# A change to a kernel

A Trainium2 kernel in Tile for eight cores. Each change is traced through the code before it is run; then its result is given, and at the end why.

## The reference

~~~python
import numpy as np
import jax
import jax.numpy as jnp
def _softmax(x, axis=-1):
    return jax.nn.softmax(x, axis=axis)
def _gelu(x):
    return jax.nn.gelu(x, approximate=True)
def _silu(x):
    return jax.nn.silu(x)
def _sigmoid(x):
    return jax.nn.sigmoid(x)
def _layernorm(x, axis=-1, eps=1e-05):
    m = jnp.mean(x, axis=axis, keepdims=True)
    v = jnp.var(x, axis=axis, keepdims=True)
    return (x - m) / jnp.sqrt(v + eps)
def _scatter_add(tgt, idx, src, axis=0):
    return tgt.at[idx].add(src)
def _segment_sum(src, seg, n):
    return jax.ops.segment_sum(src, seg, n)
kernel_name = 'mk_macaron_d1_jaxref_r4_72aa84'
def setup_float32(seed: int=0):
    np.random.seed(seed)
    _w = jnp.asarray
    def _L0_attn_setup():
        import jax, jax.numpy as jnp
        import numpy as np
        B, S, D = (2, 512, 512)
        N_HEADS, N_KV_HEADS = (16, 4)
        HEAD_DIM = D // N_HEADS
        def _apply_rope(xh, positions):
            Dh = xh.shape[-1]
            half = Dh // 2
            freqs = 1.0 / 10000.0 ** (jnp.arange(half, dtype=jnp.float32) / half)
            angles = positions[:, None].astype(jnp.float32) * freqs[None, :]
            cos, sin = (jnp.cos(angles), jnp.sin(angles))
            xp = xh.reshape(*xh.shape[:-1], half, 2)
            x0, x1 = (xp[..., 0], xp[..., 1])
            r0 = x0 * cos - x1 * sin
            r1 = x0 * sin + x1 * cos
            return jnp.stack([r0, r1], axis=-1).reshape(xh.shape)
        key = jax.random.key(0)
        ks = jax.random.split(key, 5)
        x = jax.random.normal(ks[0], (B, S, D), dtype=jnp.float32)
        W_q = jax.random.normal(ks[1], (D, D), dtype=jnp.float32) * 0.02
        W_k = jax.random.normal(ks[2], (D, N_KV_HEADS * HEAD_DIM), dtype=jnp.float32) * 0.02
        W_v = jax.random.normal(ks[3], (D, N_KV_HEADS * HEAD_DIM), dtype=jnp.float32) * 0.02
        W_o = jax.random.normal(ks[4], (D, D), dtype=jnp.float32) * 0.02
        return {'x': x, 'W_q': W_q, 'W_k': W_k, 'W_v': W_v, 'W_o': W_o}
    _L0_attn_in = _L0_attn_setup()
    def _L0_ffn_setup():
        import jax, jax.numpy as jnp
        import numpy as np
        def _sparsify_2to4(h):
            B, S, I = h.shape
            g = h.reshape(B, S, I // 4, 4)
            a = jnp.abs(g)
            _, idx = jax.lax.top_k(a, 2)
            pos = jnp.arange(4)
            mask = (pos == idx[..., 0:1]) | (pos == idx[..., 1:2])
            return (g * mask.astype(g.dtype)).reshape(B, S, I)
        key = jax.random.key(0)
        k1, k2, k3, k4 = jax.random.split(key, 4)
        B, S, H, I = (4, 512, 512, 2048)
        x = jax.random.normal(k1, (B, S, H), dtype=jnp.float32)
        w_gate = jax.random.normal(k2, (H, I), dtype=jnp.float32) / np.sqrt(H)
        w_up = jax.random.normal(k3, (H, I), dtype=jnp.float32) / np.sqrt(H)
        w_down = jax.random.normal(k4, (I, H), dtype=jnp.float32) / np.sqrt(I)
        return {'x': x, 'w_gate': w_gate, 'w_up': w_up, 'w_down': w_down}
    _L0_ffn_in = _L0_ffn_setup()
    _d = {'L0_attn_x': _L0_attn_in['x'], 'L0_attn_W_q': _L0_attn_in['W_q'], 'L0_attn_W_k': _L0_attn_in['W_k'], 'L0_attn_W_v': _L0_attn_in['W_v'], 'L0_attn_W_o': _L0_attn_in['W_o'], 'L0_ffn_w_gate': _L0_ffn_in['w_gate'], 'L0_ffn_w_up': _L0_ffn_in['w_up'], 'L0_ffn_w_down': _L0_ffn_in['w_down']}
    _x0 = _d['L0_attn_x']
    _d['L0_attn_x'] = jax.random.normal(jax.random.fold_in(jax.random.key(0), 1), (8, 512, 512), dtype=_x0.dtype)
    del _x0
    return _d
def reference_float32(L0_attn_x, L0_attn_W_q, L0_attn_W_k, L0_attn_W_v, L0_attn_W_o, L0_ffn_w_gate, L0_ffn_w_up, L0_ffn_w_down):
    def _L0_attn_ref(x, W_q, W_k, W_v, W_o):
        import jax, jax.numpy as jnp
        import numpy as np
        B, S, D = (2, 512, 512)
        N_HEADS, N_KV_HEADS = (16, 4)
        HEAD_DIM = D // N_HEADS
        def _apply_rope(xh, positions):
            Dh = xh.shape[-1]
            half = Dh // 2
            freqs = 1.0 / 10000.0 ** (jnp.arange(half, dtype=jnp.float32) / half)
            angles = positions[:, None].astype(jnp.float32) * freqs[None, :]
            cos, sin = (jnp.cos(angles), jnp.sin(angles))
            xp = xh.reshape(*xh.shape[:-1], half, 2)
            x0, x1 = (xp[..., 0], xp[..., 1])
            r0 = x0 * cos - x1 * sin
            r1 = x0 * sin + x1 * cos
            return jnp.stack([r0, r1], axis=-1).reshape(xh.shape)
        b, s, d = x.shape
        positions = jnp.arange(s)
        rep = N_HEADS // N_KV_HEADS
        Q = (x @ W_q).reshape(b, s, N_HEADS, HEAD_DIM).transpose(0, 2, 1, 3)
        K = (x @ W_k).reshape(b, s, N_KV_HEADS, HEAD_DIM).transpose(0, 2, 1, 3)
        V = (x @ W_v).reshape(b, s, N_KV_HEADS, HEAD_DIM).transpose(0, 2, 1, 3)
        Qr = _apply_rope(Q, positions)
        K_rep = jnp.tile(K, (1, rep, 1, 1))
        V_rep = jnp.tile(V, (1, rep, 1, 1))
        Kr = _apply_rope(K_rep, positions)
        scores = jnp.einsum('bhqd,bhkd->bhqk', Qr, Kr) / HEAD_DIM ** 0.5
        weights = jax.nn.softmax(scores, axis=-1)
        out = jnp.einsum('bhqk,bhkd->bhqd', weights, V_rep)
        out = out.transpose(0, 2, 1, 3).reshape(b, s, d)
        return out @ W_o
    def _L0_ffn_ref(x, w_gate, w_up, w_down):
        import jax, jax.numpy as jnp
        import numpy as np
        def _sparsify_2to4(h):
            B, S, I = h.shape
            g = h.reshape(B, S, I // 4, 4)
            a = jnp.abs(g)
            _, idx = jax.lax.top_k(a, 2)
            pos = jnp.arange(4)
            mask = (pos == idx[..., 0:1]) | (pos == idx[..., 1:2])
            return (g * mask.astype(g.dtype)).reshape(B, S, I)
        h = jax.nn.silu(jnp.einsum('bsh,hi->bsi', x, w_gate)) * jnp.einsum('bsh,hi->bsi', x, w_up)
        h_sparse = _sparsify_2to4(h)
        return jnp.einsum('bsi,ih->bsh', h_sparse, w_down)
    x = L0_attn_x
    x = x + 0.5 * _L0_ffn_ref(_layernorm(x, axis=-1), L0_ffn_w_gate, L0_ffn_w_up, L0_ffn_w_down)
    x = x + _L0_attn_ref(_layernorm(x, axis=-1), L0_attn_W_q, L0_attn_W_k, L0_attn_W_v, L0_attn_W_o)
    x = x + 0.5 * _L0_ffn_ref(_layernorm(x, axis=-1), L0_ffn_w_gate, L0_ffn_w_up, L0_ffn_w_down)
    return x
_drawn_inputs = setup_float32
def setup_float32(seed=0):
    import zlib
    import numpy as np
    out = dict(_drawn_inputs(seed))
    spreads = {}
    factors = {'L0_attn_W_q': 8.0, 'L0_attn_W_k': 8.0, 'L0_attn_W_v': 5.002, 'L0_attn_W_o': 5.093}
    for name, (base, spread) in spreads.items():
        noise = np.random.default_rng([zlib.crc32(name.encode()), seed]).standard_normal(out[name].shape)
        drawn = base * np.exp(spread * noise) if base else spread * noise
        out[name] = jnp.asarray(drawn.astype(out[name].dtype))
    for name, factor in factors.items():
        out[name] = (out[name] * factor).astype(out[name].dtype)
    return out
def setup_inputs():
    return {k: jnp.asarray(v).astype(jnp.bfloat16) for k, v in setup_float32(0).items()}
def reference(**inputs):
    out = reference_float32(**{k: v.astype(jnp.float32) for k, v in inputs.items()})
    return jax.tree.map(lambda v: v.astype(jnp.bfloat16), out)
~~~

## The kernel

This version passes the check below.

~~~python
import numpy as np
import concourse.bass as bass
from concourse import mybir
BF = mybir.dt.bfloat16
F16 = mybir.dt.float16
F32 = mybir.dt.float32
I16 = mybir.dt.int16
U16 = mybir.dt.uint16
Alu = mybir.AluOpType
Act = mybir.ActivationFunctionType
AX = mybir.AxisListType.X
D, S, I = 512, 512, 2048
EPS = 1e-5
def input_shard_spec():
    return {"L0_attn_x": (("core_a", "core_b", "hbm"), None, None)}
def _tables():
    half = 16
    freqs = 1.0 / 10000.0 ** (np.arange(half, dtype=np.float32) / half)
    ang = np.arange(S, dtype=np.float32)[:, None] * freqs[None, :]
    cos, sin = np.cos(ang).astype(np.float32), np.sin(ang).astype(np.float32)
    c = np.zeros((32, S), np.float32)
    s = np.zeros((32, S), np.float32)
    c[0::2], c[1::2] = cos.T, cos.T
    s[0::2], s[1::2] = -sin.T, sin.T
    swap = np.zeros((128, 128), np.float32)
    for i in range(128):
        swap[i, i ^ 1] = 1.0
    r = np.float32(32.0 ** -0.25)
    return np.tile(c, (4, 1)) * r, np.tile(s, (4, 1)) * r, swap, np.eye(128, dtype=np.float32)
def kernel(tc, ins, outs):
    nc = tc.nc
    x_in = ins["L0_attn_x"]
    out = outs[0]
    V, A, G, PE = nc.vector, nc.scalar, nc.gpsimd, nc.tensor
    const = tc.sbuf_pool(name="const", bufs=1)
    work = tc.sbuf_pool(name="work", bufs=2)
    psum = tc.psum_pool(name="psum", bufs=1)
    with const as cp, work as wp, psum as pp:
        head = tc.manual_schedule()
        head.__enter__()
        xb = [cp.tile([128, D], BF, name=f"xb{t}") for t in range(4)]
        xr = x_in[0].rearrange("(t p) d -> t p d", p=128)
        ctab, stab, swapm, eye = _tables()
        ident = cp.tile([128, 128], F16, name="ident")
        swp = cp.tile([128, 128], F16, name="swp")
        cos_t = cp.tile([128, S], F16, name="cos_t")
        sin_t = cp.tile([128, S], F16, name="sin_t")
        wg = [cp.tile([128, 4, 512], BF, name=f"wg{b}") for b in range(4)]
        wu = [cp.tile([128, 4, 512], BF, name=f"wu{b}") for b in range(4)]
        wd = [cp.tile([128, 4, 512], BF, name=f"wd{b}") for b in range(4)]
        wq = cp.tile([128, 4, 512], BF, name="wq")
        wk = cp.tile([128, 4, 128], BF, name="wk")
        wv = cp.tile([128, 4, 128], BF, name="wv")
        wo = cp.tile([128, 4, 512], BF, name="wo")
        gr = ins["L0_ffn_w_gate"].rearrange("(k p) i -> p k i", p=128)
        ur = ins["L0_ffn_w_up"].rearrange("(k p) i -> p k i", p=128)
        dr = ins["L0_ffn_w_down"].rearrange("(b p j) h -> b p j h", p=128, j=4)
        def ld_g(e, b):
            e.dma_start(out=wg[b][:], in_=gr[:, :, b * 512:(b + 1) * 512])
        def ld_u(e, b):
            e.dma_start(out=wu[b][:], in_=ur[:, :, b * 512:(b + 1) * 512])
        def ld_d(e, b):
            e.dma_start(out=wd[b][:], in_=dr[b])
        def ld_w(e, dst, name):
            e.dma_start(out=dst[:], in_=ins[name].rearrange("(k p) i -> p k i", p=128))
        sy, sc = nc.sync, nc.scalar
        sy.dma_start(out=xb[0][:], in_=xr[0])
        sc.dma_start(out=xb[1][:], in_=xr[1])
        G.dma_start(out=ident[:], in_=nc.inline_tensor(eye, name="eye_c")[:, :])
        ld_g(sy, 0)
        ld_u(sc, 0)
        sy.dma_start(out=xb[2][:], in_=xr[2])
        sy.dma_start(out=xb[3][:], in_=xr[3])
        ld_g(sy, 1)
        ld_u(sy, 1)
        ld_d(sy, 0)
        ld_g(sy, 2)
        ld_u(sy, 2)
        ld_d(sy, 1)
        ld_g(sy, 3)
        ld_u(sy, 3)
        ld_d(sy, 2)
        ld_d(sy, 3)
        ld_w(sy, wk, "L0_attn_W_k")
        ld_w(sy, wq, "L0_attn_W_q")
        ld_w(sy, wv, "L0_attn_W_v")
        ld_w(sy, wo, "L0_attn_W_o")
        G.dma_start(out=swp[:], in_=nc.inline_tensor(swapm, name="swap_c")[:, :])
        G.dma_start(out=cos_t[:], in_=nc.inline_tensor(ctab, name="cos_c")[:, :])
        G.dma_start(out=sin_t[:], in_=nc.inline_tensor(stab, name="sin_c")[:, :])
        two_eye = cp.tile([128, 128], BF, name="two_eye")
        G.dma_start(out=two_eye[:], in_=nc.inline_tensor(2.0 * eye, name="eye2_c")[:, :])
        nhalf = cp.tile([128, 1], F32, name="nhalf")
        G.memset(nhalf[:], -0.5)
        warm = cp.tile([128, 1], F32, name="warm")
        A.activation(warm[:], nhalf[:], Act.Silu)
        vv = cp.tile([128, 4, 4, 33], F16, name="vv")
        turn = [0]
        def bank(tag="sa"):
            return pp.tile([128, 512], F32, name="sa", tag="sa", bufs=6)
        def bank2():
            turn[0] = (turn[0] + 1) % 3
            tag = "sb" if turn[0] == 0 else "sa"
            return [bank(tag), bank(tag)]
        def acc_tile(i, shape):
            return pp.tile(shape, F32, name=f"acc{i}", tag=f"acc{i}", bufs=1)
        def ln_stats(src):
            st = wp.tile([128, 6], F32, name="bnst", tag="bnst", bufs=3)
            V.bn_stats(st[:], src)
            return src, st
        def ln_rstd(sv, eps=EPS):
            src, st = sv
            mv = wp.tile([128, 2], F32, name="bnmv", tag="bnmv", bufs=3)
            rs = wp.tile([128, 2], F32, name="bnrs", tag="bnrs", bufs=3)
            V.bn_aggr(mv[:], st[:])
            V.tensor_scalar(rs[:, 0:1], mv[:, 1:2], eps, None, Alu.add)
            G.tensor_tensor(rs[:, 1:2], rs[:, 0:1], nhalf[:], Alu.pow)
            return src, mv, rs
        def ln_norm(sv):
            src, mv, rs = sv
            xn = wp.tile([128, D], F16, name="xn", tag="xn", bufs=3)
            V.tensor_scalar(xn[:], src, mv[:, 0:1], rs[:, 1:2], Alu.subtract, Alu.mult)
            return xn
        def ln_a(*srcs, eps=EPS):
            st = [ln_stats(x)[1] for x in srcs]
            mv = wp.tile([128, 2, 2], F32, name="bnmv2", tag="bnmv2", bufs=2)
            rs = wp.tile([128, 2, 2], F32, name="bnrs2", tag="bnrs2", bufs=2)
            for i in range(2):
                V.bn_aggr(mv[:, i, :], st[i][:])
            V.tensor_scalar(rs[:, 0, :], mv[:, :, 1], eps, None, Alu.add)
            G.tensor_tensor(rs[:, 1, :], rs[:, 0, :], nhalf[:].to_broadcast([128, 2]), Alu.pow)
            return [ln_norm((x, mv[:, i, :], rs[:, :, i])) for i, x in enumerate(srcs)]
        def t_tile(tag="sa"):
            return pp.tile([128, 4, 128], F16, name="tp", tag="sa" if tag == "sb" else tag, bufs=1 if tag == "acc0" else 6)
        def ln_b(xn, dstT, t, tag="sa"):
            tp = t_tile(tag)
            for k in range(4):
                PE.transpose(tp[:, k, :], xn[:, k * 128:(k + 1) * 128], ident[:])
            A.copy(dstT[:, :, t * 128:(t + 1) * 128], tp[:])
        class Ffn:
            def __init__(self, xT, c0, n, tanh=False):
                self.xT, self.c0, self.n, self.tanh = xT, c0, n, tanh
                self.s, self.hs = {}, {}
            def mm(self, ps, w, b, j0, js):
                n = self.n
                lw = w[b][:].rearrange("p k (c j) -> p k j c", j=4)
                for j in js:
                    for k in range(4):
                        PE.matmul(ps[:, j * n:(j + 1) * n], lhsT=lw[:, k, j0 + j, :],
                                  rhs=self.xT[:, k, self.c0:self.c0 + n], start=(k == 0), stop=(k == 3))
            def gu(self, b):
                n, J = self.n, 512 // self.n
                s16 = wp.tile([128, 4, n], F16, name="s16", tag="s16", bufs=3)
                u16 = wp.tile([128, 4, n], F16, name="u16", tag="u16", bufs=2)
                for j0 in range(0, 4, J):
                    gp, up = bank2()
                    self.mm(gp, wg, b, j0, range(J))
                    A.activation(s16[:, j0:j0 + J, :], gp[:].rearrange("p (j n) -> p j n", j=J), Act.Silu)
                    self.mm(up, wu, b, j0, range(J))
                    A.copy(u16[:, j0:j0 + J, :], up[:].rearrange("p (j n) -> p j n", j=J))
                self.s[b] = s16, u16
            def gu_steps(self, b):
                n = self.n
                if self.tanh:
                    if b % 2 == 0:
                        self.pair = wp.tile([128, 4, 2 * n], F16, name="s16", tag="s16", bufs=3)
                        self.s[b] = self.pair, None
                    s16 = self.pair[:, :, n * (b % 2):n * (b % 2 + 1)]
                    u16 = wp.tile([128, 4, n], F16, name="u16", tag="u16", bufs=2)
                else:
                    s16 = wp.tile([128, 4, n], F16, name="s16", tag="s16", bufs=3)
                    u16 = wp.tile([128, 4, n], F16, name="u16", tag="u16", bufs=2)
                    self.s[b] = s16, u16
                gp = bank("sb")
                gv = gp[:].rearrange("p (j n) -> p j n", j=4)
                self.mm(gp, wg, b, 0, (0, 1))
                yield 1
                self.mm(gp, wg, b, 0, (2, 3))
                if self.tanh:
                    t16 = wp.tile([128, 4, n], F16, name="t16", tag="t16", bufs=1)
                    g16 = wp.tile([128, 4, n], F16, name="g16", tag="g16", bufs=1)
                    self.t16 = t16
                    A.activation(t16[:], gv, Act.Tanh, scale=0.5)
                    A.copy(g16[:], gv)
                    V.tensor_scalar(t16[:], t16[:], 1.0, None, Alu.add)
                    G.tensor_tensor(t16[:], t16[:], g16[:], Alu.mult)
                else:
                    A.activation(s16[:], gv, Act.Silu)
                yield 1
                up = bank("sb")
                self.mm(up, wu, b, 0, (0, 1))
                yield 1
                self.mm(up, wu, b, 0, (2, 3))
                A.copy(u16[:], up[:].rearrange("p (j n) -> p j n", j=4))
                if self.tanh:
                    G.tensor_tensor(s16, t16[:], u16[:], Alu.mult)
                yield 1
            def sp(self, b, hmul=None):
                for _ in self.sp_steps(b, hmul):
                    pass
            def sp_steps(self, b, hmul=None):
                s16, u16 = self.s.pop(b)
                n = 2 * self.n if self.tanh else self.n
                if self.tanh:
                    h = s16
                else:
                    h = wp.tile([128, 4, n], F16, name="h", tag="h", bufs=2)
                    V.tensor_tensor(h[:], s16[:], u16[:], Alu.mult)
                ab = wp.tile([128, 7, n], F16, name="ab", tag="ab", bufs=2)
                if self.tanh:
                    yield 1
                V.tensor_single_scalar(ab[:, 0:4, :].bitcast(U16), h[:].bitcast(U16), 0x7FFF, Alu.bitwise_and)
                V.tensor_scalar(ab[:, 4:7, :].bitcast(I16), ab[:, 0:3, :].bitcast(I16), 1, None, Alu.add)
                yield 1
                mx = wp.tile([128, 2, 2, n], F16, name="mx", tag="mx", bufs=1)
                V.tensor_tensor(mx[:, 0], ab[:, 2:5:2, :], ab[:, 3:6:2, :], Alu.max)
                V.tensor_tensor(mx[:, 1], ab[:, 2:5:2, :], ab[:, 3:6:2, :], Alu.min)
                yield 1
                th = wp.tile([128, 2, 2, n], F16, name="th", tag="th", bufs=1)
                a0 = ab[:, 1:5, :]
                pr = bass.AP(a0.tensor, a0.offset, [list(a0.ap[0]), [2 * n, 2], [3 * n, 2], [1, n]])
                def bc(i):
                    return mx[:, i].unsqueeze(2).to_broadcast([128, 2, 2, n])
                V.tensor_tensor(th[:], pr, bc(0), Alu.min)
                yield 1
                V.tensor_tensor(th[:], th[:], bc(1), Alu.max)
                if self.tanh:
                    yield 1
                mk = wp.tile([128, 4, n], F16, name="mk", tag="mk", bufs=2)
                V.tensor_tensor(mk[:], ab[:, 0:4, :], th[:].rearrange("p a b n -> p (a b) n"), Alu.is_ge)
                hs = wp.tile([128, 4, n], F16, name="hs", tag="hs", bufs=4)
                if self.tanh:
                    for i in range(2):
                        c = slice(i * self.n, i * self.n + self.n)
                        G.tensor_tensor(hs[:, :, c], mk[:, :, c], h[:, :, c], Alu.mult)
                        self.hs[b + i] = hs[:, :, c]
                else:
                    (hmul or G).tensor_tensor(hs[:], mk[:], h[:], Alu.mult)
                    self.hs[b] = hs
                yield 1
            def dn(self, b, accs, res=None):
                hs = self.hs.pop(b)
                for tt, acc in enumerate(accs):
                    if b == 0 and res is not None:
                        PE.matmul(acc[:], lhsT=two_eye[:], rhs=res[tt][:], start=True, stop=False)
                    for j in range(4):
                        PE.matmul(acc[:], lhsT=hs[:, j, tt * 128:(tt + 1) * 128], rhs=wd[b][:, j, :],
                                  start=(b == 0 and j == 0 and res is None), stop=(b == 3 and j == 3))
        x1 = [cp.tile([128, D], F16, name=f"x1_{t}") for t in range(4)]
        x2 = [cp.tile([128, D], F32, name=f"x2_{t}") for t in range(4)]
        xT1 = cp.tile([128, 4, S], F16, name="xT1")
        xT2 = cp.tile([128, 4, S], F16, name="xT2")
        xT3 = xT1
        qT = [cp.tile([128, S], F16, name=f"qT{m}") for m in range(4)]
        kz = [cp.tile([128, S], F16, name=f"kz{g}") for g in range(4)]
        def proj_mm(lw, c0):
            ps = bank()
            for k in range(4):
                PE.matmul(ps[:, 0:256], lhsT=lw(k), rhs=xT2[:, k, c0:c0 + 256], start=(k == 0), stop=(k == 3))
            return ps
        def q_cp(ps, dst, c0):
            q16 = wp.tile([128, 256], F16, name="q16", tag="q16", bufs=8)
            A.copy(q16[:], ps[:, 0:256])
            return q16, dst, c0
        def rope_proj(dst, lw, c0):
            return q_cp(proj_mm(lw, c0), dst, c0)
        def q_mm(half, m):
            return proj_mm(lambda k: wq[:, k, m * 128:(m + 1) * 128], half * 256)
        def rope_fin(st):
            for _ in rope_steps(st):
                pass
        def rope_steps(st, dv=False):
            q16, dst, c0 = st
            n = 256
            ps = bank()
            PE.matmul(ps[:, 0:n], lhsT=swp[:], rhs=q16[:], start=True, stop=True)
            yield 1
            yield 1
            t1 = wp.tile([128, n], F16, name="t1", tag="t1", bufs=2)
            t2 = wp.tile([128, n], F16, name="t2", tag="t2", bufs=2)
            G.tensor_tensor(t1[:], q16[:], cos_t[:, c0:c0 + n], Alu.mult)
            if dst is None and c0 > 0:
                V.tensor_tensor(t2[:], ps[:, 0:n], sin_t[:, c0:c0 + n], Alu.mult)
                for g in range(4):
                    r = slice(32 * g, 32 * g + 32)
                    V.tensor_tensor(kz[g][r, c0:c0 + n], t1[r, :], t2[r, :], Alu.add)
                return
            if dv:
                V.tensor_tensor(t2[:], ps[:, 0:n], sin_t[:, c0:c0 + n], Alu.mult)
            else:
                A.copy(t2[:], ps[:, 0:n])
                G.tensor_tensor(t2[:], t2[:], sin_t[:, c0:c0 + n], Alu.mult)
            if dst is None:
                G.tensor_tensor(t2[:], t2[:], t1[:], Alu.add)
                for g in range(4):
                    r = slice(32 * g, 32 * g + 32)
                    A.copy(kz[g][r, c0:c0 + n], t2[r, :])
            else:
                G.tensor_tensor(dst[:, c0:c0 + n], t1[:], t2[:], Alu.add)
        def k_proj(half):
            return rope_proj(None, lambda k: wk[:, k, :], half * 256)
        def q_proj(half, m):
            return rope_proj(qT[m], lambda k: wq[:, k, m * 128:(m + 1) * 128], half * 256)
        def k_tile(t):
            ps = bank()
            for k in range(4):
                PE.matmul(ps[:, 0:128], lhsT=wk[:, k, :], rhs=xT2[:, k, t * 128:(t + 1) * 128], start=(k == 0), stop=(k == 3))
            q16 = wp.tile([128, 128], F16, name="k16", tag="k16", bufs=2)
            A.copy(q16[:], ps[:, 0:128])
            return q16, slice(t * 128, (t + 1) * 128)
        def k_fin(ks):
            t1 = wp.tile([128, 256], F16, name="kt1", tag="kt1", bufs=1)
            t2 = wp.tile([128, 256], F16, name="kt2", tag="kt2", bufs=1)
            for i, (q16, c) in enumerate(ks):
                ps = bank()
                PE.matmul(ps[:, 0:128], lhsT=swp[:], rhs=q16[:], start=True, stop=True)
                d = slice(128 * i, 128 * i + 128)
                V.tensor_tensor(t1[:, d], q16[:], cos_t[:, c], Alu.mult)
                V.tensor_tensor(t2[:, d], ps[:, 0:128], sin_t[:, c], Alu.mult)
            for g in range(4):
                r = slice(32 * g, 32 * g + 32)
                V.tensor_tensor(kz[g][r, 256:512], t1[r, :], t2[r, :], Alu.add)
        def v_proj(t):
            ps = bank()
            for k in range(4):
                PE.matmul(ps[:, 0:128], lhsT=xT2[:, k, t * 128:(t + 1) * 128], rhs=wv[:, k, :], start=(k == 0), stop=(k == 3))
            A.copy(vv[:, t, :, 0:32], ps[:, 0:128].rearrange("p (g d) -> p g d", g=4))
        def two():
            return [acc_tile(i, [128, 512]) for i in range(2)]
        def emit1(t0, acc):
            for i in range(2):
                V.scalar_tensor_tensor(x1[t0 + i][:], acc[i][:], 0.5, xb[t0 + i][:], Alu.mult, Alu.add)
            return ln_a(x1[t0][:], x1[t0 + 1][:])
        fa, fb = Ffn(xT1, 0, 256), Ffn(xT1, 256, 256)
        xn = ln_a(xb[0][:], xb[1][:])
        for t in range(2):
            ln_b(xn[t], xT1, t)
        fa.gu(0)
        xn = ln_a(xb[2][:], xb[3][:])
        for g in range(4):
            G.memset(kz[g][:], 0.0)
        G.memset(vv[:], 1.0)
        head.__exit__(None, None, None)
        fa.sp(0)
        for t in range(2):
            ln_b(xn[t], xT1, 2 + t)
        fa.gu(1)
        fa.sp(1)
        fa.gu(2)
        acc = two()
        fa.dn(0, acc)
        fa.sp(2)
        fa.gu(3)
        fa.dn(1, acc)
        fa.sp(3)
        fb.gu(0)
        fa.dn(2, acc)
        fb.sp(0)
        fb.gu(1)
        fa.dn(3, acc)
        xn = emit1(0, acc)
        fb.sp(1)
        fb.gu(2)
        acc = two()
        fb.dn(0, acc, xb[2:4])
        fb.sp(2)
        fb.gu(3)
        A.activation(warm[:], fb.s[3][0][:, 3, 255:256], Act.Exp)
        fb.dn(1, acc)
        for t in range(2):
            ln_b(xn[t], xT2, t)
        fb.sp(3, V)
        kp = k_proj(0)
        qp = [q_proj(0, m) for m in range(2)]
        fb.dn(2, acc)
        rope_fin(kp)
        v_proj(0)
        v_proj(1)
        with tc.manual_schedule(engines={mybir.EngineType.DVE, mybir.EngineType.Pool, mybir.EngineType.PE, mybir.EngineType.Activation}):
            fb.dn(3, acc)
            a0 = ln_rstd(ln_stats(acc[0][:]), 4.0 * EPS)
            a1 = ln_rstd(ln_stats(acc[1][:]), 4.0 * EPS)
            n0, n1 = ln_norm(a0), ln_norm(a1)
            qm = [q_mm(0, m) for m in (2, 3)]
            rope_fin(qp[0])
            qp += [q_cp(ps, qT[2 + i], 0) for i, ps in enumerate(qm)]
            ln_b(n0, xT2, 2)
            tp = t_tile()
            for k in range(4):
                PE.transpose(tp[:, k, :], n1[:, k * 128:(k + 1) * 128], ident[:])
            V.tensor_copy(xT2[:, :, 384:512], tp[:])
            A.activation(x1[2][:], acc[0][:], Act.Copy, scale=0.5)
            ks = [k_tile(2), k_tile(3)]
            A.activation(x1[3][:], acc[1][:], Act.Copy, scale=0.5)
            k_fin(ks)
            rope_fin(qp[1])
            v_proj(2)
            v_proj(3)
        pend, av, o16 = {}, {}, {}
        cur = {}
        AHEAD = 2
        PAIR = 32
        def s_mm(i):
            t, m, g = i // 16, i // 4 % 4, i % 4
            ps = bank()
            PE.matmul(ps[:], lhsT=qT[m][:, t * 128:(t + 1) * 128], rhs=kz[g][:], start=True, stop=True)
            cur[i] = ps
        def s_pair(i):
            t, m, g = i // 16, i // 4 % 4, i % 4
            pss = [bank(), bank()]
            for d in range(2):
                r = slice(32 * (g + d), 32 * (g + d) + 32)
                PE.matmul(pss[d][:], lhsT=qT[m][r, t * 128:(t + 1) * 128], rhs=kz[g + d][r, :], start=True, stop=True)
                cur[i + d] = pss[d]
        def score(i):
            t, m, g = i // 16, i // 4 % 4, i % 4
            if g == 0:
                cur["p"] = wp.tile([128, 4, 512], F16, name="p16", tag="p16", bufs=3)
                cur["n"] = wp.tile([128, 4], F32, name="nm", tag="nm", bufs=4)
            p16, nm, ps = cur["p"], cur["n"], cur.pop(i)
            V.tensor_reduce(nm[:, g:g + 1], ps[:], AX, Alu.max, negate=True)
            A.activation(p16[:, g, :], ps[:], Act.Exp, bias=nm[:, g:g + 1])
            if g == 3:
                pT = wp.tile([128, 16, 128], F16, name="pT", tag="pT", bufs=3)
                nc.sync.dma_start_transpose(pT[:], p16[:].rearrange("p g k -> p (g k)"))
                pend[t, m] = pT
        def av_steps(t, m):
            if m == 0:
                o16[t] = wp.tile([128, 16, 32], F16, name="o16", tag="o16", bufs=2)
            if m % 2 == 0:
                av[t] = acc_tile(0 if (t, m) == (0, 2) else 1, [128, 8, 33])
            a = av[t]
            pT = pend.pop((t, m))
            for g in range(4):
                for kt in range(4):
                    PE.matmul(a[:, 4 * (m % 2) + g, :], lhsT=pT[:, 4 * g + kt, :], rhs=vv[:, kt, g, :],
                              start=(kt == 0), stop=(kt == 3))
                if g < 3 and m != 3:
                    yield 1
            if m % 2 == 1:
                yield 1
                rc = wp.tile([128, 8], F32, name="rc", tag="rc", bufs=2)
                V.reciprocal(rc[:], a[:, :, 32])
                V.tensor_tensor(o16[t][:, 4 * m - 4:4 * m + 4, :], a[:, :, 0:32],
                                rc[:].unsqueeze(2).to_broadcast([128, 8, 32]), Alu.mult)
            yield 1
        def fin_steps(t):
            tag = ("sb", "acc0", "sa", "sa")[t]
            tp = t_tile(tag)
            of = o16.pop(t)[:].rearrange("p h d -> p (h d)")
            for k in range(4):
                PE.transpose(tp[:, k, :], of[:, k * 128:(k + 1) * 128], ident[:])
            oT = wp.tile([128, 4, 128], F16, name="oT", tag="oT", bufs=2)
            for _ in range(0 if t == 0 else 1):
                yield 1
            (V.tensor_copy if t == 0 else A.copy)(oT[:], tp[:])
            for _ in range(1 if t == 0 else 1):
                yield 1
            ps = acc_tile(0, [128, 512]) if tag == "acc0" else bank(tag)
            PE.matmul(ps[:], lhsT=ident[:], rhs=x1[t][:], start=True, stop=False)
            for k in range(4):
                PE.matmul(ps[:], lhsT=oT[:, k, :], rhs=wo[:, k, :], start=False, stop=(k == 3))
            for _ in range(1 if t == 0 else 1):
                yield 1
            sv = x2[t][:], ln_stats(ps[:])[1]
            A.copy(x2[t][:], ps[:])
            for _ in range(0 if t == 0 else 1):
                yield 1
            sv = ln_rstd(sv)
            for _ in range(1 if t == 0 else 1):
                yield 1
            xn = ln_norm(sv)
            for _ in range(0 if t == 0 else 1):
                yield 1
            tp = t_tile()
            for k in range(4):
                PE.transpose(tp[:, k, :], xn[:, k * 128:(k + 1) * 128], ident[:])
            for _ in range(1 if t == 0 else 1):
                yield 1
            (V.tensor_copy if t == 0 else A.copy)(xT3[:, :, t * 128:(t + 1) * 128], tp[:])
        def q_steps(half, m):
            ps = q_mm(half, m)
            yield 1
            st = q_cp(ps, qT[m], half * 256)
            for _ in range(5):
                yield 1
            yield from rope_steps(st, True)
        yb = xb
        PIECES = [(0, 0, 512), (1, 0, 512), (2, 0, 512), (3, 0, 256), (3, 256, 256)]
        every = [cp.tile([128, 8, n], BF, name=f"every{i}") for i, (t, c, n) in enumerate(PIECES)]
        f2 = [Ffn(xT3, t * 128, 128, tanh=(t < 2)) for t in range(4)]
        acc2 = {}
        def emit2(p):
            t, c, n = PIECES[p]
            V.scalar_tensor_tensor(yb[t][:, c:c + n], acc2[p][:, 0:n], 0.25 if f2[t].tanh else 0.5,
                                   x2[t][:, c:c + n], Alu.mult, Alu.add)
        LAG = 2
        unit_at = [29, 34, 39, 44, 50, 54, 58, 62, 66, 70, 74, 78, 82, 86, 90, 94]
        live, spq, dnq, at = [], [], [], {}
        def start(sub, g):
            at.setdefault(sub, []).append(g)
        def dn_steps(i):
            t, b = divmod(i, 4)
            ps = [p for p in range(5) if PIECES[p][0] == t]
            if b == 0:
                for k, p in enumerate(ps):
                    acc2[p] = bank() if k else acc_tile(1 if t == 2 else 0, [128, 512])
            hs = f2[t].hs.pop(b)
            for p in ps:
                _, c, n = PIECES[p]
                for j in range(4):
                    PE.matmul(acc2[p][:, 0:n], lhsT=hs[:, j, :], rhs=wd[b][:, j, c:c + n],
                              start=(b == 0 and j == 0), stop=(b == 3 and j == 3))
                    if j % len(ps) == len(ps) - 1 and j < 3:
                        yield 1
                if b == 3:
                    emit2(p)
                    done.append(p)
                if p != ps[-1]:
                    yield 1
        done = []
        for s in range(16):
            start([10, 14, 18, 22, 28, 32, 36, 39, 44, 48, 52, 55, 60, 64, 68, 71][s], av_steps(s // 4, s % 4))
        for t in range(4):
            start([24, 41, 57, 73][t], fin_steps(t))
        for m in range(4):
            start([0, 3, 6, 9][m], q_steps(1, m))
        for u in range(16):
            start(unit_at[u], f2[u // 4].gu_steps(u % 4))
        sp_at = {unit_at[u] + 8: u - 1 for u in (1, 3, 5, 7)}
        sp_at.update({unit_at[u] + 5: u for u in range(8, 16)})
        def run_sub(i):
            if i + AHEAD < 64:
                if i < PAIR:
                    s_mm(i + AHEAD)
                elif i % 2 == 0:
                    s_pair(i + AHEAD)
            if i < 64:
                score(i)
            live.extend(at.pop(i, []))
            if i in sp_at:
                u = sp_at.pop(i)
                spq.append((u, f2[u // 4].sp_steps(u % 4, V if u >= 8 else None)))
            for g in list(live):
                if not next(g, 0):
                    live.remove(g)
            for _ in range(len(spq)):
                u, g = spq[0]
                if not next(g, 0):
                    spq.pop(0)
                    if u < 8:
                        dnq.extend([(i + 4, dn_steps(u)), (i + 5, dn_steps(u + 1))])
                    else:
                        dnq.append((i + 3 if u < 12 else unit_at[15] + 4, dn_steps(u)))
                    if not spq:
                        break
            for _ in range(2 if i >= 72 and len(dnq) > 1 else 1):
                if dnq and dnq[0][0] <= i and not next(dnq[0][1], 0):
                    dnq.pop(0)
        OPEN = 70
        pool_order = tc.manual_schedule(engines={mybir.EngineType.Pool})
        step_order = tc.manual_schedule(engines={mybir.EngineType.PE, mybir.EngineType.DVE, mybir.EngineType.Activation})
        step_order.__enter__()
        for i in range(AHEAD):
            s_mm(i)
        live.extend([rope_steps(qp[2], True), rope_steps(qp[3], True)])
        for i in range(OPEN):
            if i == 32:
                step_order.__exit__(None, None, None)
            if i == 50:
                pool_order.__enter__()
            run_sub(i)
            if i == unit_at[8]:
                A.activation(warm[:], f2[1].t16[:, 3, 127:128], Act.Silu)
        orr = out.rearrange("r (t p) d -> t p r d", p=128)
        with tc.collective(replica_groups=[list(range(8))], shared_outs=[e[:] for e in every], sems=5) as cc:
            incs, got = {}, {}
            def send(p):
                t, c, n = PIECES[p]
                incs[p] = cc.remote_dma_broadcast_einops(every[p][:], yb[t][:, c:c + n], remote_sem=cc.sems[p], repeat="R p f -> S p R f")
            def recv(p):
                t, c, n = PIECES[p]
                cc.wait_inc(cc.sems[p], incs[p], acquire=[every[p][:]])
                nc.sync.dma_start(out=orr[t][:, :, c:c + n], in_=every[p][:])
            i = OPEN
            while at or live or spq or dnq or sp_at:
                run_sub(i)
                for p in done:
                    if p not in incs:
                        send(p)
                        got[p] = i + 5
                for p in list(got):
                    if got[p] <= i and p < 3:
                        recv(p)
                        got.pop(p)
                i += 1
            for p in sorted(got):
                recv(p)
        pool_order.__exit__(None, None, None)
~~~

## The check

Each version is built for the chip and then run in the instruction-level simulator with its race detector on. The run must end, and the outputs must be finite and agree with the reference within bounds. A version can fail by a data race, a semaphore race, a deadlock, NaN or inf, wrong values, a read of memory that it has not written, or a refusal by the build. The simulator fills memory that was never written with NaN and refuses most reads of bytes that still belong to an earlier tile. Tile gives a tile its slot at its first write; tiles of one tag take their slots in the order in which the code first writes them, while other ready work may be reordered; a deadlock over slots is found when the kernel is built.

## Change 1, to the kernel above

~~~diff
--- before.py
+++ after.py
@@ -495,7 +495,7 @@
             V.scalar_tensor_tensor(yb[t][:, c:c + n], acc2[p][:, 0:n], 0.25 if f2[t].tanh else 0.5,
                                    x2[t][:, c:c + n], Alu.mult, Alu.add)
         LAG = 2
-        unit_at = [29, 34, 39, 44, 50, 54, 58, 62, 66, 70, 74, 78, 82, 86, 90, 94]
+        unit_at = [28, 32, 36, 40, 46, 50, 54, 58, 62, 66, 70, 74, 78, 82, 86, 90]
         live, spq, dnq, at = [], [], [], {}
         def start(sub, g):
             at.setdefault(sub, []).append(g)
~~~

### Trace

1. There is one hunk. It replaces `unit_at`, the sub-step at which each of the sixteen second-FFN `gu_steps` generators starts: 29,34,39,44,50,54,… becomes 28,32,36,40,46,50,…,90. It drives `start(unit_at[u], ...)`, `sp_at`, the `unit_at[15] + 4` floor in `dnq` and the Silu warm-up at `unit_at[8]`. Affected storage: reads of `xT3`, tags `s16`, `u16`, `sa`, `hs`, `acc0`, `acc1`. No shape or semaphore changes.

2. Who writes `xT3`? `xT3 = xT1`, filled by `ln_b(..., xT1, t)` for the first FFN and rewritten by the last line of `fin_steps(t)`, columns t*128 to t*128+128. `f2[t]` reads those columns through `self.xT[:, k, self.c0:self.c0 + n]`, with c0 = 128t. The question is whether each tile's first unit is still issued after that write.

3. Tile 0: `start(24, fin_steps(0))`. The loops with `0 if t == 0` yield nothing, leaving four yields: after the oT copy, the wo matmuls, `ln_rstd` and the transposes. These fall at 24, 25, 26, 27; the copy into `xT3` is at 28. Unit 0 now starts at 28. `live` runs in append order, and `fin_steps(0)` was appended at 24, so its copy precedes the gate matmuls in the same sub-step. Tile 0 closes, on list order alone.

4. Tile 1: `start(41, fin_steps(1))`. Here every loop yields once: after transposes (41), oT copy (42), wo matmuls (43), x2 copy (44), `ln_rstd` (45), `ln_norm` (46), second transposes (47). The `A.copy` into `xT3[:, :, 128:256]` comes at 48. Unit 4 belongs to `f2[1]` and now starts at `unit_at[4]` = 46; before it was 50.

5. In `gu_steps`, `self.mm(gp, wg, b, 0, (0, 1))` is issued at 46 and `self.mm(gp, wg, b, 0, (2, 3))` at 47. Both read columns 128:256 ahead of the copy in code order. The up matmuls come at 48 and 49; at 48 `fin_steps` runs first, so these read the new columns. All four gate groups of block 0 therefore use the first FFN's layernorm.

6. Could reordering rescue this? After sub-step 32 PE and Activation are no longer manually ordered, but dependencies follow the traced accesses: the gate read precedes the write, a write-after-read edge. The copy waits for the stale matmuls. Hence the accesses are ordered, with no race; the bytes were written long before by `ln_b`, so the read is of finite, initialized data in the same live tile.

7. Tile 2: `fin_steps(2)` starts at 57, copy at 64; unit 8 moves from 66 to 62, so gate matmuls at 62 and 63 are stale. Tile 3: start 73, copy at 80; unit 12 moves from 82 to 78, so 78 and 79 are stale. In the old list 50, 66 and 82 each followed the copy at 48, 64 and 80 by two.

8. Does a stall come first? `sp_at` keys become 40, 48, 58, 66 and 67, 71, …, 95: no collision that would drop a unit. From unit 4 on every start shifts by the same four, so the `s16` spacing is unchanged: unit 10 writes at 71 while sp(6), at 66, is finishing, the same gap as 75 against 70. Activation may wait there while DVE and Pool go on, so no cycle shows.

9. `acc0`: `fin_steps(1)` writes its wo result at 43 and reads it at 44. sp(0) starts at 40, has six yields, ends at 46, and queues dn(0) for 50, after that use. `acc1`: tile 3's normalization is at 72; sp(6) ends at 69, sp(8) ends about 73, so dn(8) is at 76 or later. At 62 the warm-up reads `t16`, last written by unit 7 at 59. These close.

10. Size of the error: for tiles 1 to 3, 512 of 2048 gate channels use the LN of the original x instead of x2. Weight factors of 8 and about 5 make attention's addition large beside x, so the two normalizations differ greatly. The gate, the 2:4 mask and a quarter of the down sum are wrong on three quarters of the rows.

11. Ranking: the stale gate reads are certain in issue order for three tiles; slot and accumulator concerns closed. The forecast is finite but wrong output. The remaining doubt is whether the unseen bounds tolerate it, since the final FFN enters with factor 0.5 beside a large residual.

Verdict before the run: it gives wrong values (chance of passing: 5 in 100).

### Result

The version gave wrong values.

~~~text
AssertionError: relative error 3.403328e-02 > 2e-2
assert 0.0340332820358552 < 0.02
~~~

## Trying a fix

Steps 5 and 7 found it: relative error 3.403328e-02 against 2e-2 fits stale `xT3` columns read by units 4, 8 and 12. Their starts must be at least 48, 64 and 80. Moving `fin_steps` instead would run into the attention output it consumes, finished one sub-step before.

~~~diff
--- before.py
+++ after.py
@@ -496,5 +496,5 @@
                                    x2[t][:, c:c + n], Alu.mult, Alu.add)
         LAG = 2
-        unit_at = [28, 32, 36, 40, 46, 50, 54, 58, 62, 66, 70, 74, 78, 82, 86, 90]
+        unit_at = [28, 32, 36, 40, 48, 52, 56, 60, 64, 68, 72, 76, 80, 84, 88, 92]
         live, spq, dnq, at = [], [], [], {}
         def start(sub, g):
~~~

Each `fin_steps` entered `live` before its tile's first unit, so at 48, 64 and 80 the copy precedes the gate matmuls in code. Starts stay earlier than 50, 66 and 82. `sp_at` has distinct keys; from unit 4 the `s16` gaps are unchanged, and dn(8) is due at 77, after `acc1` is normalized at 72. The risk left is a slot cycle from the new interleaving, unlikely since lists two sub-steps either side completed, or a second numeric fault hidden beneath. Chance of passing: 92 in 100.

The patched version passed the check.

The pass confirms that starts at 48, 64 and 80 are late enough, and that no slot cycle or second fault reported by the check lay behind; the patched version was not run on a chip. It cures the fault. It gives up two of the four sub-steps by which change 1 advanced units 4 to 15, and keeps the first four units' new starts. The starts at 48, 64 and 80, like unit 0's at 28, now rest on `live` order, with no spare sub-step.

## Why change 1 failed

The deciding rule comes from the code and Tile's tracking of accesses: a read traced before a write becomes a write-after-read dependency, so the copy waits for the stale read and no race is reported.

A chip would be harmed too, because the wrong order is in the program itself.

The trace in hindsight. The forecast before the run of change 1 was right. Steps 4, 5 and 7 decided it.

Two details are off. Step 8 has sp(6) still finishing when unit 10 writes at 71, but in code order sp(6) ends at 69, as step 9 itself says, so the write follows it. Step 9 says "sp(8) ends about 73"; the `range(len(spq))` loop gives sp(8) one step at 70 and two at 71, and it ends at 72, queued for 75. dn(8) still waits behind dn(6) and dn(7), so `acc1` remains closed. In the patched version sp(8) ends at 74.

The failing result settles step 11's doubt about the unseen bound.

To carry over. When start times of staged generators move earlier over a buffer reused from a previous phase, count the yields of the generator that refills it and compare its last write with the consumer's first read, tile by tile. Dependency tracking keeps a too-early read ordered but does not make it fresh.
